# A change to a kernel

A Trainium2 kernel in raw Bass. Each change is traced through the code before it is run; then its result is given, and at the end why.

## The inputs

From the reference program:

~~~python
kernel_name = 'mk_adaln_d1_jaxref_r8_816e53'
~~~

The reference program's inputs, by name, type and shape:

~~~text
L0_attn_x: float32 [32, 256, 128]
L0_attn_W_q: float32 [128, 1024]
L0_attn_W_k: float32 [128, 1024]
L0_attn_W_v: float32 [128, 1024]
L0_attn_W_gate: float32 [128, 1024]
L0_attn_b_gate: float32 [1024]
L0_attn_W_o: float32 [1024, 128]
L0_ffn_shared_gate: float32 [256, 128]
L0_ffn_shared_up: float32 [256, 128]
L0_ffn_shared_down: float32 [128, 256]
L0_ffn_gate_w: float32 [8, 128, 256]
L0_ffn_up_w: float32 [8, 128, 256]
L0_ffn_down_w: float32 [8, 256, 128]
L0_ffn_router_w: float32 [8, 128]
L0_ffn_routing_bias: float32 [8]
L0_c: float32 [32, 128]
L0_wmod: float32 [128, 768]
~~~

## The kernel

This version passes the check below. Parts that the changes do not touch are left out, as marked.

~~~python
import math
import concourse.bass as bass
from concourse import mybir
from contextlib import ExitStack
B, T, D = 32, 256, 128
HEADS, DK = 16, 64
P = 128
PAIRS = HEADS * DK // P
CHUNKS = T // P
TILES = B * T // P
E, TOP = 8, 2
I = 256
IT = I // P
NE = E + 1
STEP = 512
ST = STEP // P
STEPS = B * T // STEP
SLICE = E * 2 * I // B
EPS = 1e-5
GATE_FLOOR = 0.25
W_ORDER = (2, 0, 1, 3)
GROWTH_MAX = 1e30
GROWTH_CAP = 1e31
def block_kernel(nc, x, W_q, W_k, W_v, W_gate, b_gate, W_o, shared_gate, shared_up, shared_down,
                 gate_w, up_w, down_w, router_w, routing_bias, c, wmod, out):
    f32, f32r, i32, u32 = mybir.dt.float32, mybir.dt.float32r, mybir.dt.int32, mybir.dt.uint32
    ALU, ACT = mybir.AluOpType, mybir.ActivationFunctionType
# ... lines 28 to 30 left out
    ctx = ExitStack()
    with ctx:
        def sb(name, shape, dt=f32):
            return ctx.enter_context(nc.sbuf_tensor(name, shape, dt))
        def sem(name):
            return ctx.enter_context(nc.semaphore(name))
        gate_rows_dram = nc.dram_tensor("gate_rows_dram", [B, 2, D], f32, kind="Internal").ap()
# ... lines 38 to 42 left out
        down = sb("down", [P, NE, IT, D])
        wo = sb("wo", [P, PAIRS, D])
        ga_all = sb("ga_all", [P, B, D])
        gb_all = sb("gb_all", [P, B, D])
        ident = sb("ident", [P, P])
        cap = sb("cap", [P, P])
        causal = sb("causal", [P, P])
        mod = sb("mod", [P, 4, B])
        half_bg = sb("half_bg", [P, PAIRS])
        neg_bg = sb("neg_bg", [P, PAIRS])
        bgT = sb("bgT", [P, PAIRS])
        rwT = sb("rwT", [P, E])
        rbias = sb("rbias", [P, E])
# ... lines 56 to 62 left out
        rows8 = sb("rows8", [E, 2, P])
        shared = sb("shared", [P, 4608])
        w_in = shared[:, 0:4 * HEADS * DK].rearrange("p (m n) -> p m n", m=4)
        shared_gu_in = shared[:, 4096:4608]
# ... lines 67 to 83 left out
        ex = sb("ex", [P, 2, T])
        ga_t = sb("ga_t", [P, 2, T])
        gi_t = sb("gi_t", [P, 2, T])
        F = sb("F", [P, 2, T])
        G = sb("G", [P, 2, T])
        kt = sb("kt", [P, 2, T])
        qz = sb("qz", [P, 2, CHUNKS, 2, P])
        kx = sb("kx", [P, 2, P])
        A = sb("A", [P, 2, 2, 3, P])
        y_sb = sb("y_sb", [P, CHUNKS, D])
        grown = sb("grown", [P, 2])
        lg = sb("lg", [P, ST, E])
        inv_e = sb("inv_e", [P, ST, E])
# ... lines 97 to 113 left out
        table = sb("table", [P, 1])
        flag_p = sb("flag_p", [P, 1])
        ones = sb("ones", [P, 1])
        flag = sb("flag", [1, 1], i32)
        reverse = sb("reverse", [P, P])
        band = sb("band", [P, P + DK])
        banks = [ctx.enter_context(nc.psum_tensor(f"bank{n}", [P, 512], f32)) for n in range(8)]
        QK, Z, SD, SX, O, M = banks[0:2], banks[2], banks[3:5], banks[5], banks[6], banks[7]
        V = M
        Y = SX
        GU, DN, M2, R = [banks[0:2], banks[2:4]], banks[4:6], banks[6], banks[7]
        s_c, s_wmod, s_rows, s_x, s_sh_in, s_misc, s_gu_in = (sem(n) for n in (
            "c_loaded", "wmod_loaded", "rows_loaded", "x_loaded", "shared_expert_loaded", "misc_loaded", "gu_loaded"))
        s_x_next, s_x_rest = sem("x_next_loaded"), sem("x_rest_loaded")
        s_ident, s_const = sem("ident_ready"), sem("consts_ready")
        s_ce, s_cs, s_cT_ps, s_cT = sem("c_exp"), sem("c_silu"), sem("cT_psum"), sem("cT_ready")
# ... lines 130 to 132 left out
        s_rows_ps, s_rowsT = sem("rows_psum"), sem("rowsT_ready")
# ... lines 134 to 139 left out
        s_dve = sem("vector_step")
        s_pool = sem("pool_step")
        s_mv, s_rs, s_xn, s_T, s_hf, s_hl = (sem(n) for n in (
            "moments_ready", "rstd_ready", "xn_ready", "xT_psum", "h_ready", "h_split"))
        s_z, s_qk, s_te, s_a, s_kt, s_qt, s_kx = (sem(n) for n in (
            "z_psum", "qk_psum", "tanh_exp", "gates_ready", "k_scaled", "q_scaled", "k_across"))
        s_sd, s_sx, s_am, s_ax, s_av, s_o = (sem(n) for n in (
            "diag_psum", "across_psum", "diag_masked", "across_copied", "o_psum", "o_copied"))
        s_vp, s_v, s_y, s_ys, s_xu = (sem(n) for n in (
            "v_psum", "v_copied", "y_psum", "y_copied", "x_updated"))
        s_fg, s_th, s_at = sem("products_scanned"), sem("tanh_ready"), sem("gate_ready")
        s_xn2, s_mv2, s_rs2, s_T2, s_hf2, s_hl2 = (sem(n) for n in (
            "xn2_ready", "moments2_ready", "rstd2_ready", "xT2_psum", "h2_ready", "h2_split"))
        s_r, s_lg, s_le, s_wt = sem("router_psum"), sem("logits_ready"), sem("logits_exp"), sem("weights_ready")
        s_g, s_u, s_silu, s_act = sem("gate_psum"), sem("up_psum"), sem("silu_ready"), sem("act_ready")
        s_dn, s_cb, s_add, s_fin, s_out = (sem(n) for n in (
            "down_psum", "down_scaled", "expert_added", "x_final", "out_stored"))
        s_gflag, s_fps, s_flag = sem("growth_flag"), sem("flag_psum"), sem("flag_ready")
# ... lines 158 to 162 left out
        def growing(eng):
            eng.wait_ge(s_flag, 1)
            return eng.If(eng.value_load(flag[0:1, 0:1], min_val=0, max_val=1) > 0)
        def not_growing(eng):
            return eng.If(eng.value_load(flag[0:1, 0:1], min_val=0, max_val=1) < 1)
        block = ctx.enter_context(nc.Block())
        @block.sync
        def _(sp):
# ... lines 171 to 173 left out
            for m, w in ((2, W_gate), (0, W_q)):
                sp.dma_start(w_in[:, m, :], w).then_inc(s_w_in[m], 16)
            sp.dma_start(rows8[:, 0, :], b_gate.rearrange("(g p) -> g p", p=P)).then_inc(s_rows, 16)
            sp.dma_start(rows8[:, 1, :], router_w).then_inc(s_rows, 16)
            for m, w in ((1, W_k), (3, W_v)):
                sp.dma_start(w_in[:, m, :], w).then_inc(s_w_in[m], 16)
            sp.dma_start(xs[:, 2:4, :], x_tiles[:, 2:4, :]).then_inc(s_x_next, 16)
            sp.dma_start(ga_all[:, 0:2, :], shared_gate.rearrange("(i p) h -> p i h", p=P)).then_inc(s_sh_in, 16)
            sp.dma_start(ga_all[:, 2:4, :], shared_up.rearrange("(i p) h -> p i h", p=P)).then_inc(s_sh_in, 16)
            sp.dma_start(ga_all[:, 4:6, :].rearrange("p i h -> p (i h)"), shared_down).then_inc(s_sh_in, 16)
            sp.dma_start(wo[:, :, :], W_o.rearrange("(g p) d -> p g d", p=P)).then_inc(s_wo, 16)
            sp.dma_start(xs[:, 4:TILES, :], x_tiles[:, 4:TILES, :]).then_inc(s_x_rest, 16)
# ... lines 186 to 189 left out
            def load_gates(k, gates, signal):
                rows = gate_rows_dram[:, k, :].rearrange("(a b) d -> a b d", a=1)
                sp.dma_start(gates[:, :, :], rows.broadcast_to([P, B, D])).then_inc(signal, 16)
            load_gates(0, ga_all, s_ga)
            stage = gu_in.rearrange("p (e m n) -> p e m n", e=E, m=2)
# ... lines 195 to 197 left out
            sp.dma_start(down[:, 1:NE, :, :].rearrange("p e i d -> p (e i) d"),
                         down_w.rearrange("e (i p) d -> p (e i) d", p=P)).then_inc(s_misc, 16)
            sp.dma_start(rbias[:, :], routing_bias.rearrange("(a e) -> a e", a=1).broadcast_to([P, E])).then_inc(s_misc, 16)
            sp.wait_ge(s_gusplit, B)
            load_gates(1, gb_all, s_gb)
# ... lines 203 to 209 left out
        @block.gpsimd
        def _(pool):
            g = nc.gpsimd
            for credited in (s_sx, s_ys, s_am, s_ax, s_o, s_xu, s_fin, s_cb, s_add, s_fo):
                pool.sem_inc(credited, 1)
            g.memset(ident[:, :], 0.0).then_inc(s_pool, 1)
            g.memset(causal[:, :], 1.0).then_inc(s_pool, 1)
            pool.wait_ge(s_pool, 2)
            g.affine_select(out=ident[:, :], in_=ident[:, :], compare_op=ALU.not_equal, fill=1.0,
                            base=0, pattern=[[-1, P]], channel_multiplier=1).then_inc(s_ident, 1)
            g.affine_select(out=causal[:, :], in_=causal[:, :], compare_op=ALU.is_ge, fill=0.0,
                            base=0, pattern=[[1, P]], channel_multiplier=-1).then_inc(s_const, 1)
            g.iota(iota8[:, :], pattern=[[1, E]], base=0, channel_multiplier=0,
                   allow_small_or_imprecise_dtypes=True).then_inc(s_const, 1)
            g.memset(qz[:, :, :, :, :], 0.0).then_inc(s_const, 1)
            g.memset(A[:, :, :, :, :], 0.0).then_inc(s_const, 1)
            g.memset(neg_half[:, :], -0.5).then_inc(s_pool, 1)
            g.memset(ones[:, :], 1.0).then_inc(s_pool, 1)
            g.memset(inv_e[:, :, :], math.exp(-1.0)).then_inc(s_pool, 1)
            g.memset(cap[:, :], GROWTH_CAP).then_inc(s_const, 1)
            g.memset(grown[:, :], 0.0).then_inc(s_const, 1)
            pool.wait_ge(s_pool, 5)
            def alone(semaphore, count):
                count = count if isinstance(count, int) else pool.to_reg(count)
                pool.wait_ge(s_ident, 1)
                pool.wait_ge(semaphore, count)
            def inverse_std(moments, n_tiles, count, signal):
                alone(moments, count)
                g.tensor_scalar(veps[:, 0:n_tiles], mv[:, 0:n_tiles, 1], EPS, None, ALU.add).then_inc(s_veps, 1)
                pool.wait_ge(s_veps, count if moments is s_mv else count + B)
                g.tensor_tensor(rstd[:, 0:n_tiles], veps[:, 0:n_tiles], neg_half[:, 0:n_tiles], ALU.pow).then_inc(signal, 1)
            def gates(n, par):
                alone(s_th, n)
                g.tensor_scalar(ga_t[:, par, :], th[:, par, :], 0.5, 0.5, ALU.mult, ALU.add).then_inc(s_at, 1)
                alone(s_te, n)
                g.tensor_scalar(gi_t[:, par, :], ex[:, par, :], 1.0, 1.0, ALU.mult, ALU.add).then_inc(s_a, 1)
            def body(b, last):
                for p in range(1, PAIRS + 1):
                    if not (last and p >= PAIRS - 1):
                        gates(b * PAIRS + p + 2, (p + 1) % 2)
                    if p == 2 and not last:
                        inverse_std(s_mv, CHUNKS, b + 2, s_rs)
                if not last:
                    update_x(b)
            def update_x(b):
                pool.wait_ge(s_ys, b + 2)
                pool.wait_ge(s_ga, 16)
                gate = ga_all[:, ds(b, 1), :].broadcast_to([P, CHUNKS, D])
                g.tensor_tensor(y_sb[:, :, :], y_sb[:, :, :], gate, ALU.mult).then_inc(s_pool, 1)
                pool.wait_ge(s_pool, b + 6)
                rows = xs[:, ds(b * CHUNKS, CHUNKS), :]
                g.tensor_tensor(rows, rows, y_sb[:, :, :], ALU.add).then_inc(s_xu, 1)
            inverse_std(s_mv, CHUNKS, 1, s_rs)
            gates(1, 0)
            gates(2, 1)
            with pool.Fori(0, B - 1) as b:
                body(b, False)
            body(B - 1, True)
            with growing(pool):
# ... lines 269 to 272 left out
                for h in range(2):
                    half = reverse[:, h * DK:(h + 1) * DK]
                    g.affine_select(out=half, in_=half, compare_op=ALU.not_equal, fill=1.0,
                                    base=-((h + 1) * DK - 1), pattern=[[1, DK]], channel_multiplier=1).then_inc(s_fc, 1)
                    column = (h + 1) * DK - 1
                    pool.wait_ge(s_fc, 2 * h + 3)
                    g.memset(band[h * DK:(h + 1) * DK, column:column + 1], 1.0).then_inc(s_fc, 1)
                    pool.wait_ge(s_fc, 2 * h + 4)
                with pool.Fori(0, B) as b:
# ... lines 282 to 285 left out
            def logits_exp(n):
                pool.wait_ge(s_lg, n)
                g.tensor_tensor(lg_e[:, :, :], inv_e[:, :, :], lg[:, :, :], ALU.pow).then_inc(s_le, 1)
# ... lines 289 to 293 left out
            def expert_step(j, last):
# ... lines 295 to 305 left out
                a4 = acc[:, :, :].rearrange("p (b a) d -> p b a d", a=CHUNKS)
                g.tensor_tensor(a4, a4, gate, ALU.mult).then_inc(s_pool, 1)
                pool.wait_ge(s_pool, j + B + 6)
                rows = xs[:, ds(j * ST, ST), :]
                g.tensor_tensor(rows, rows, acc[:, :, :], ALU.add).then_inc(s_fin, 1)
            with pool.Fori(0, STEPS - 1) as j:
                expert_step(j, False)
            expert_step(STEPS - 1, True)
        @block.scalar
        def _(sc):
            a = nc.scalar
            sc.wait_ge(s_c, 16)
            a.activation(c_e[:, :], c_in[:, :], ACT.Exp, scale=-1.0).then_inc(s_ce, 1)
            def modulate(shift, b):
                return mod[:, shift + 1, ds(b, 1)], mod[:, shift, ds(b, 1)]
            def tanh_exp(n, p, par):
                sc.wait_ge(s_z, n)
                a.activation(th[:, par, :], Z[:, 0:T], ACT.Tanh, scale=0.5, bias=half_bg[:, p:p + 1]).then_inc(s_th, 1)
                a.activation(ex[:, par, :], Z[:, 0:T], ACT.Exp, scale=-1.0, bias=neg_bg[:, p:p + 1]).then_inc(s_te, 1)
            def copy_v(n, half, chunk):
                sc.wait_ge(s_vp, n)
                a.activation(v_sb[:, chunk, half * 512:(half + 1) * 512], V[:, :], ACT.Copy).then_inc(s_v, 1)
            def h_attention(b, n):
                sc.wait_ge(s_T, n)
                scale, shift = modulate(0, b)
                a.activation(h_full[:, 0:T], M[:, 0:T], ACT.Identity, scale=scale, bias=shift).then_inc(s_hf, 1)
            def copy_o(n, p):
                sc.wait_ge(s_av, n)
                a.activation(oT[:, p, :], O[:, 0:T], ACT.Copy).then_inc(s_o, 1)
            for k, m in enumerate(W_ORDER):
                if k == 1:
                    sc.wait_ge(s_rowsT, 1)
                    a.activation(half_bg[:, :], bgT[:, :], ACT.Copy, scale=0.5)
                    a.activation(neg_bg[:, :], bgT[:, :], ACT.Copy, scale=-1.0).then_inc(s_const, 1)
                if k == 2:
                    sc.wait_ge(s_mod, 1)
                    h_attention(0, 1)
                sc.wait_ge(s_w_in[m], 16)
                a.activation(w_hi[:, m, :], w_in[:, m, :], ACT.Copy).then_inc(s_whi, 1)
            sc.wait_ge(s_const, 7)
            def body(b, last):
                for p in range(PAIRS):
                    n = b * PAIRS + p + 1
                    more = not (last and p == PAIRS - 1)
                    if more:
                        tanh_exp(n + 1, (p + 1) % PAIRS, (p + 1) % 2)
                    if p < 2:
                        copy_v(b * 4 + 3 + p, 1, p)
                    if p == 6 and not last:
                        h_attention(b + 1, b + 2)
                    if p == 7 and not last:
                        copy_v(b * 4 + 5, 0, 0)
                    sc.wait_ge(s_sx, n + 1)
                    a.activation(A[:, p % 2, :, 1, :], SX[:, 0:2 * P].rearrange("p (h t) -> p h t", h=2),
                                 ACT.Copy).then_inc(s_ax, 1)
                    if p > 0:
                        copy_o(n - 1, p - 1)
                if not last:
                    copy_v(b * 4 + 6, 0, 1)
                copy_o(b * PAIRS + PAIRS, PAIRS - 1)
                sc.wait_ge(s_y, b + 1)
                sc.wait_ge(s_xu, b + 1)
                a.activation(y_sb[:, :, :], Y[:, 0:CHUNKS * D].rearrange("p (c d) -> p c d", c=CHUNKS),
                             ACT.Copy).then_inc(s_ys, 1)
            tanh_exp(1, 0, 0)
            copy_v(1, 0, 0)
# ... lines 372 to 375 left out
            with growing(sc):
                with sc.Fori(0, B) as b:
                    sc.wait_ge(s_fT, b + 1)
                    scale, shift = modulate(0, b)
                    a.activation(h_full[:, 0:T], M[:, 0:T], ACT.Identity, scale=scale, bias=shift).then_inc(s_fh, 1)
                    with sc.Fori(0, PAIRS) as p:
                        sc.wait_ge(s_fp, b * PAIRS + p + 1)
                        a.activation(seq_a, QK[1][:, 0:T], ACT.Tanh, scale=0.5, bias=half_bg[:, ds(p, 1)]).then_inc(s_fa, 1)
            def h_experts(j, n):
                sc.wait_ge(s_T2, n)
                for k in range(STEP // T):
                    scale, shift = modulate(2, j * (STEP // T) + k)
                    ins = a.activation(h_full[:, k * T:(k + 1) * T], M2[:, k * T:(k + 1) * T], ACT.Identity,
                                       scale=scale, bias=shift)
                ins.then_inc(s_hf2, 1)
            def silus(j, e):
                for i in range(IT):
                    u = j * NE * IT + e * IT + i + 1
                    sc.wait_ge(s_g, u)
                    a.activation(silu[:, i, :], GU[i][0][:, :], ACT.Silu).then_inc(s_silu, 1)
            def scale_down(j, e):
                sc.wait_ge(s_dn, j * NE + e + 1)
                bank = DN[e % 2][:, :].rearrange("p (n d) -> p n d", n=ST)
                if e == 0:
                    sc.wait_ge(s_fin, j + 1)
                    a.activation(acc[:, :, :], bank, ACT.Copy).then_inc(s_cb, 1)
                    return
                if e == 1:
# ... lines 404 to 409 left out
            def expert_step(j, last):
                silus(j, 0)
                for e in range(1, NE):
                    silus(j, e)
                    if e == 5 and not last:
                        h_experts(j + 1, j + 2)
                    scale_down(j, e - 1)
                scale_down(j, NE - 1)
# ... lines 418 to 423 left out
        def _(dve):
            v = nc.vector
            own = [0]
            def then(ins):
                own[0] += 1
                ins.then_inc(s_dve, 1)
                dve.wait_ge(s_dve, own[0])
            def alone(semaphore, count):
                count = count if isinstance(count, int) else dve.to_reg(count)
                dve.wait_ge(s_ident, 1)
                dve.wait_ge(semaphore, count)
            def moments(tile0, n_tiles, base, signal):
                for n in range(n_tiles):
                    rows = xs[:, ds(tile0 + n, 1), :].rearrange("p a d -> p (a d)")
                    st = v.bn_stats(stats[:, n, :], rows)
                st.then_inc(s_st, 1)
                alone(s_st, base)
                for n in range(n_tiles):
                    ag = v.bn_aggr(mv[:, n, :], stats[:, n, :])
                ag.then_inc(signal, 1)
            def normalise(tile0, n_tiles, ready, count, signal):
                dve.wait_ge(ready, count)
                for n in range(n_tiles):
                    rows = xs[:, ds(tile0 + n, 1), :].rearrange("p a d -> p (a d)")
                    ins = v.tensor_scalar(xn[:, n, :], rows, mv[:, n, 0:1], rstd[:, n:n + 1], ALU.subtract, ALU.mult)
                ins.then_inc(signal, 1)
            def split_h(width, ready, count, signal):
                dve.wait_ge(ready, count)
                v.tensor_copy(h_hi[:, 0:width], h_full[:, 0:width]).then_inc(s_hh, 1)
                dve.wait_ge(s_hh, count if ready is s_hf else count + B)
                v.tensor_tensor(h_lo[:, 0:width], h_full[:, 0:width], h_hi[:, 0:width].bitcast(f32),
                                ALU.subtract).then_inc(signal, 1)
            dve.wait_ge(s_ce, 1)
            then(v.tensor_scalar(c_e[:, :], c_e[:, :], 1.0, None, ALU.add))
            then(v.reciprocal(c_s[:, :], c_e[:, :]))
            v.tensor_tensor(c_s[:, :], c_s[:, :], c_in[:, :], ALU.mult).then_inc(s_cs, 1)
            dve.wait_ge(s_cT_ps, 1)
            v.tensor_copy(cT[:, :], QK[0][:, 0:B]).then_inc(s_cT, 1)
            dve.wait_ge(s_x, 16)
            moments(0, CHUNKS, 1, s_mv)
            normalise(0, CHUNKS, s_rs, 1, s_xn)
            dve.wait_ge(s_mod_ps, 1)
            for k in range(4):
                ps = QK[1][:, k * B:(k + 1) * B]
                last = v.tensor_scalar(mod[:, k, :], ps, float(k % 2), None, ALU.add)
            last.then_inc(s_mod, 1)
            dve.wait_ge(s_rows_ps, 1)
            v.tensor_copy(bgT[:, :], SD[0][:, 0:PAIRS]).then_inc(s_rowsT, 1)
            v.tensor_copy(rwT[:, :], SD[0][:, PAIRS:PAIRS + E]).then_inc(s_rowsT, 1)
            def low_weights(k):
                m = W_ORDER[k]
                dve.wait_ge(s_whi, k + 1)
                v.tensor_tensor(w_lo[:, m, :], w_in[:, m, :], w_hi[:, m, :].bitcast(f32), ALU.subtract).then_inc(s_wsplit, 1)
            low_weights(0)
            low_weights(1)
# ... lines 479 to 483 left out
            then(v.tensor_scalar(gsign[:, :, :], gp, 0.0, 2.0, ALU.is_ge, ALU.mult))
            then(v.tensor_scalar(grow[:, :, :], gp, -1.0, GATE_FLOOR, ALU.mult, ALU.max))
            then(v.tensor_tensor(grow[:, :, :], gp, grow[:, :, :], ALU.max))
            v.scalar_tensor_tensor(grow[:, :, :].rearrange("b k d -> b (k d)"), gsign[:, :, :].rearrange("b k d -> b (k d)"),
                                   -1.0, grow[:, :, :].rearrange("b k d -> b (k d)"), ALU.add, ALU.mult).then_inc(s_grow, 1)
            dve.wait_ge(s_sh_ps, 1)
            v.tensor_copy(shared_gu_in, SX[:, :])
            dve.wait_ge(s_sh_ps, 2)
            v.tensor_copy(down[:, 0, :, :].rearrange("p i d -> p (i d)"), O[:, 0:I]).then_inc(s_sh, 1)
            hi_flat, lo_flat = (w[:, :, :, :].rearrange("p e m n -> p (e m n)") for w in (gu_hi, gu_lo))
            def split_experts(first, raw, count):
                cols = ds(first, raw.shape[1])
                v.tensor_copy(hi_flat[:, cols], raw).then_inc(s_guhi, 1)
                dve.wait_ge(s_guhi, count)
                v.tensor_tensor(lo_flat[:, cols], raw, hi_flat[:, cols].bitcast(f32), ALU.subtract).then_inc(s_gusplit, 1)
            def products(n, par):
                dve.wait_ge(s_at, n)
                for k in range(CHUNKS):
                    cols = slice(k * P, (k + 1) * P)
                    v.tensor_tensor_scan(F[:, par, cols], ga_t[:, par, cols], ga_t[:, par, cols], 1.0, ALU.mult, ALU.min)
                dve.wait_ge(s_a, n)
                for k in range(CHUNKS):
                    cols = slice(k * P, (k + 1) * P)
                    ins = v.tensor_tensor_scan(G[:, par, cols], gi_t[:, par, cols], cap[:, :], 1.0, ALU.mult, ALU.min)
                ins.then_inc(s_fg, 1)
                dve.wait_ge(s_fg, n)
                dve.wait_ge(s_qk, n)
                v.tensor_tensor(kt[:, par, :], QK[par][:, T:2 * T], G[:, par, :], ALU.mult).then_inc(s_kt, 1)
                for h in range(2):
                    rows = slice(h * DK, (h + 1) * DK)
                    ins = v.tensor_tensor(qz[rows, par, :, h, :],
                                          QK[par][rows, 0:T].rearrange("p (c t) -> p c t", c=CHUNKS),
                                          F[rows, par, :].rearrange("p (c t) -> p c t", c=CHUNKS), ALU.mult)
                ins.then_inc(s_qt, 1)
                dve.wait_ge(s_kt, n)
                v.tensor_scalar(kx[:, par, :], kt[:, par, 0:P], F[:, par, P - 1:P], None, ALU.mult).then_inc(s_kx, 1)
                ends = G[:, par, :].rearrange("p (c t) -> p c t", c=CHUNKS)[:, :, P - 1]
                v.tensor_tensor(grown[:, :], grown[:, :], ends, ALU.max).then_inc(s_gm, 1)
            def body(b, last):
                if not last:
                    moments(b * CHUNKS + CHUNKS, CHUNKS, b + 2, s_mv)
                for p in range(PAIRS):
                    n = b * PAIRS + p + 1
                    if p == 6 and not last:
                        split_h(T, s_hf, b + 2, s_hl)
                    def next_products():
                        dve.wait_ge(s_sx, n)
                        products(n + 1, (p + 1) % 2)
                    if p < PAIRS - 1:
                        next_products()
                    alone(s_sd, n)
                    dst = A[:, p % 2, :, 0:3:2, :].rearrange("p h c t -> p c h t")
                    src = SD[p % 2][:, :].rearrange("p (c h t) -> p c h t", c=CHUNKS, h=2)
                    keep = causal[:, :].bitcast(i32).rearrange("p (a e t) -> p a e t", a=1, e=1).broadcast_to([P, CHUNKS, 2, P])
                    v.copy_predicated(dst, keep, src).then_inc(s_am, 1)
                    if p == PAIRS - 1:
                        if not last:
                            next_products()
                        dve.wait_ge(s_gu_in, 32)
                        split_experts(b * SLICE + 2 * I, gu_in[:, ds(b * SLICE, SLICE)], b + 1)
                        if last:
                            split_experts(0, shared_gu_in, B + 1)
                    if p == 4 and not last:
                        dve.wait_ge(s_x_rest, 16)
                        normalise(b * CHUNKS + CHUNKS, CHUNKS, s_rs, b + 2, s_xn)
            dve.wait_ge(s_const, 7)
            products(1, 0)
            dve.wait_ge(s_sh, 1)
            dve.wait_ge(s_x_next, 16)
            with dve.Fori(0, B - 1) as b:
                body(b, False)
            body(B - 1, True)
            dve.wait_ge(s_gm, B * PAIRS)
            v.tensor_tensor(flag_p[:, :], grown[:, 0:1], grown[:, 1:2], ALU.max).then_inc(s_gm, 1)
            dve.wait_ge(s_gm, B * PAIRS + 1)
            v.tensor_scalar(flag_p[:, :], flag_p[:, :], GROWTH_MAX, None, ALU.is_ge).then_inc(s_gflag, 1)
            dve.wait_ge(s_fps, 1)
            v.tensor_scalar(flag[:, :], Z[0:1, 0:1], 1.0, None, ALU.min).then_inc(s_flag, 1)
            with growing(dve):
                dve.wait_ge(s_xr, 16)
                dve.wait_ge(s_fc, 6)
                v.memset(kx[:, 0, :], 0.0).then_inc(s_fz, 1)
                with dve.Fori(0, B) as b:
                    for n in range(CHUNKS):
# ... lines 568 to 575 left out
                    with dve.Fori(0, PAIRS) as p:
# ... lines 577 to 579 left out
                        dve.wait_ge(s_fp, n)
                        v.tensor_copy(seq_qk, QK[0][:, :]).then_inc(s_fq, 1)
                        dve.wait_ge(s_fa, n)
                        v.tensor_copy(seq_v, QK[1][:, T:2 * T]).then_inc(s_fq, 1)
                        v.tensor_scalar(seq_a, seq_a, 0.5, 0.5, ALU.mult, ALU.add).then_inc(s_fq, 1)
                        with dve.Fori(0, DK) as i:
                            m = (b * PAIRS + p) * DK + i + 1
# ... lines 587 to 591 left out
                            dve.wait_ge(s_fb, m)
                            v.tensor_tensor(seq_kv, V[:, 0:T], seq_qk[:, T:2 * T], ALU.mult).then_inc(s_fv, 1)
                            dve.wait_ge(s_fv, m * 2 - 1)
                            v.tensor_tensor_scan(seq_S, seq_a, seq_kv, 0.0, ALU.mult, ALU.add).then_inc(s_fv, 1)
# ... lines 596 to 610 left out
            def gate_times_up(j, e, i):
                u = j * NE * IT + e * IT + i + 1
                dve.wait_ge(s_silu, u)
                dve.wait_ge(s_u, u)
                v.tensor_tensor(act[:, e % 2, i, :], GU[i][1][:, :], silu[:, i, :], ALU.mult).then_inc(s_act, 1)
            def logits(n):
                dve.wait_ge(s_r, n)
                v.tensor_tensor(lg[:, :, :], R[:, 0:ST * E].rearrange("p (n e) -> p n e", n=ST),
                                rbias[:, :].rearrange("p (a e) -> p a e", a=1).broadcast_to([P, ST, E]), ALU.add).then_inc(s_lg, 1)
            def routed(j, count):
                alone(s_rt, j * 8 + count)
            def route_sigmoid(j):
                dve.wait_ge(s_le, j + 1)
                v.tensor_scalar(lg_1[:, :, :], lg_e[:, :, :], 1.0, 1.0, ALU.mult, ALU.add).then_inc(s_rt, 1)
                routed(j, 1)
                v.reciprocal(pr[:, :, :], lg_1[:, :, :]).then_inc(s_rt, 1)
                routed(j, 2)
                for n in range(ST):
                    ins = v.max(top[:, n, :], pr[:, n, :])
                ins.then_inc(s_rt, 1)
            def route_choice(j):
                routed(j, 3)
                for n in range(ST):
                    ins = v.max_index(top_i[:, n, :], top[:, n, :], pr[:, n, :])
                v.tensor_tensor(tsum[:, :], top[:, :, 0], top[:, :, 1], ALU.add).then_inc(s_rt, 1)
            def route_scores(j):
                routed(j, 4)
                v.tensor_copy(top_f[:, :, :], top_i[:, :, 0:TOP])
                v.reciprocal(trec[:, :], tsum[:, :]).then_inc(s_rt, 1)
                routed(j, 5)
                for t in range(TOP):
                    v.tensor_tensor(pick[:, t, :, :], iota8[:, :].rearrange("p (a e) -> p a e", a=1).broadcast_to([P, ST, E]),
                                    top_f[:, :, t:t + 1].broadcast_to([P, ST, E]), ALU.is_equal)
                v.tensor_tensor(score[:, :, :], top[:, :, 0:TOP],
                                trec[:, :].rearrange("p (n a) -> p n a", a=1).broadcast_to([P, ST, TOP]), ALU.mult).then_inc(s_rt, 1)
            def route_weights(j):
                routed(j, 6)
                for t in range(TOP):
                    ins = v.tensor_tensor(pick[:, t, :, :], pick[:, t, :, :],
                                          score[:, :, t:t + 1].broadcast_to([P, ST, E]), ALU.mult)
                    ins.then_inc(s_rt, 1)
                routed(j, 8)
                dve.wait_ge(s_cb, j * NE + 1)
                v.tensor_tensor(wts[:, :, :], pick[:, 0, :, :], pick[:, 1, :, :], ALU.add).then_inc(s_wt, 1)
# ... lines 655 to 677 left out
        def _(pe):
            t = nc.tensor
            def transpose(dst, src, n):
                return t.transpose(dst, src, ident[0:n, 0:n])
            def three_passes(dst, hi, lo, m_hi, m_lo):
                t.matmul(dst, hi, m_hi, start=True, stop=False)
                t.matmul(dst, hi, m_lo, start=False, stop=False)
                return t.matmul(dst, lo, m_hi, start=False, stop=True)
            wmod_sb = gb_all[:, 0:6, :]
            pe.wait_ge(s_ident, 1)
            pe.wait_ge(s_cs, 1)
            transpose(QK[0][:, 0:B], c_s[:, :], B).then_inc(s_cT_ps, 1)
            pe.wait_ge(s_cT, 1)
            pe.wait_ge(s_wmod, 16)
            for k, m in enumerate((0, 1, 3, 4)):
                last = t.matmul(QK[1][:, k * B:(k + 1) * B], wmod_sb[:, m, :], cT[:, :], start=True, stop=True)
            last.then_inc(s_mod_ps, 1)
            for k, m in enumerate((2, 5)):
                last = t.matmul(O[0:B, k * D:(k + 1) * D], cT[:, :], wmod_sb[:, m, :], start=True, stop=True)
            last.then_inc(s_grow_ps, 1)
            pe.wait_ge(s_rows, 32)
            transpose(SD[0][:, 0:PAIRS], rows8[:, 0, :], E)
            transpose(SD[0][:, PAIRS:PAIRS + E], rows8[:, 1, :], E).then_inc(s_rows_ps, 1)
            def xn_transposed(bank, n_tiles, ready, count, signal):
                pe.wait_ge(ready, count)
                for n in range(n_tiles):
                    last = transpose(bank[:, n * P:(n + 1) * P], xn[:, n, :], P)
                last.then_inc(signal, 1)
            def project_z(p):
                cols = slice(p * P, (p + 1) * P)
                three_passes(Z[:, 0:T], w_hi[:, 2, cols], w_lo[:, 2, cols], h_hi[:, 0:T], h_lo[:, 0:T]).then_inc(s_z, 1)
            def project_qk(p, par):
                cols = slice(p * P, (p + 1) * P)
                for m, off in ((0, 0), (1, T)):
                    last = three_passes(QK[par][:, off:off + T], w_hi[:, m, cols], w_lo[:, m, cols], h_hi[:, 0:T], h_lo[:, 0:T])
                last.then_inc(s_qk, 1)
            def values(half, chunk):
                cols, rows = slice(half * 512, (half + 1) * 512), slice(chunk * P, (chunk + 1) * P)
                t.matmul(V[:, :], h_hi[:, rows], w_hi[:, 3, cols], start=True, stop=False)
                t.matmul(V[:, :], h_hi[:, rows], w_lo[:, 3, cols], start=False, stop=False)
                t.matmul(V[:, :], h_lo[:, rows], w_hi[:, 3, cols], start=False, stop=True).then_inc(s_vp, 1)
            def scores(n, par):
                pe.wait_ge(s_kt, n)
                pe.wait_ge(s_qt, n)
                for k in range(CHUNKS):
                    last = t.matmul(SD[par][:, k * 2 * P:(k + 1) * 2 * P], kt[:, par, k * P:(k + 1) * P],
                                    qz[:, par, k, :, :].rearrange("p h t -> p (h t)"), start=True, stop=True)
                last.then_inc(s_sd, 1)
                pe.wait_ge(s_kx, n)
                pe.wait_ge(s_ax, n)
                t.matmul(SX[:, 0:2 * P], kx[:, par, :], qz[:, par, 1, :, :].rearrange("p h t -> p (h t)"),
                         start=True, stop=True).then_inc(s_sx, 1)
            def attend(n, p, par):
                pe.wait_ge(s_am, n + 1)
                pe.wait_ge(s_ax, n + 1)
                pe.wait_ge(s_o, n)
                for k in range(CHUNKS):
                    for h in range(2):
                        vcols = slice((2 * p + h) * DK, (2 * p + h + 1) * DK)
                        blocks = A[:, par, h, 0:2, :] if k == 0 else A[:, par, h, 2:3, :]
                        last = t.matmul(O[h * DK:(h + 1) * DK, k * P:T], v_sb[:, k, vcols],
                                        blocks.rearrange("p c t -> p (c t)"), start=(k == 0), stop=(k == CHUNKS - 1))
                last.then_inc(s_av, 1)
            def output(b):
                for k in range(CHUNKS):
                    for p in range(PAIRS):
                        if k == 0 and p == PAIRS - 1:
                            pe.wait_ge(s_o, b * PAIRS + PAIRS + 1)
                        last = t.matmul(Y[:, k * D:(k + 1) * D], oT[:, p, k * P:(k + 1) * P], wo[:, p, :],
                                        start=(p == 0), stop=(p == PAIRS - 1))
                last.then_inc(s_y, 1)
            def body(b, last):
                for p in range(PAIRS):
                    n = b * PAIRS + p + 1
                    if not (last and p == PAIRS - 1):
                        pe.wait_ge(s_te, n)
                        if p == PAIRS - 1:
                            pe.wait_ge(s_hl, b + 2)
                        project_z((p + 1) % PAIRS)
                        project_qk((p + 1) % PAIRS, (p + 1) % 2)
                    if p < 2:
                        pe.wait_ge(s_v, b * 4 + 2 + p)
                        values(1, p)
                    if p == 6 and not last:
                        xn_transposed(M, CHUNKS, s_xn, b + 2, s_T)
                    if p == 7 and not last:
                        pe.wait_ge(s_v, b * 4 + 4)
                        values(0, 0)
                    if p == 0:
                        pe.wait_ge(s_ys, b + 1)
                    scores(n, p % 2)
                    if p > 0:
                        if p == 1:
                            pe.wait_ge(s_v, b * 4 + 2)
                        if p == 5:
                            pe.wait_ge(s_v, b * 4 + 4)
                        attend(n - 1, p - 1, (p - 1) % 2)
                if not last:
                    pe.wait_ge(s_v, b * 4 + 5)
                    values(0, 1)
                attend(b * PAIRS + PAIRS, PAIRS - 1, 1)
                if last:
                    pe.wait_ge(s_gflag, 1)
                    t.matmul(Z[0:1, 0:1], flag_p[:, :], ones[:, :], start=True, stop=True).then_inc(s_fps, 1)
                output(b)
            xn_transposed(M, CHUNKS, s_xn, 1, s_T)
# ... lines 784 to 787 left out
            project_qk(0, 0)
            pe.wait_ge(s_wsplit, 4)
            values(0, 0)
            pe.wait_ge(s_sh_in, 48)
            for m in range(2):
                for i in range(IT):
                    last = transpose(SX[:, (m * IT + i) * P:(m * IT + i + 1) * P], ga_all[:, m * IT + i, :], P)
            last.then_inc(s_sh_ps, 1)
            pe.wait_ge(s_grow, 1)
            for i in range(IT):
                last = transpose(O[:, i * P:(i + 1) * P], ga_all[:, 4 + i, :], P)
            last.then_inc(s_sh_ps, 2)
            pe.wait_ge(s_v, 1)
# ... lines 801 to 806 left out
            with growing(pe):
                pe.wait_ge(s_fz, 1)
                with pe.Fori(0, B) as b:
                    xn_transposed(M, CHUNKS, s_fxn, b + 1, s_fT)
                    with pe.Fori(0, PAIRS) as p:
# ... lines 812 to 819 left out
                        with pe.Fori(0, DK) as i:
                            m = (b * PAIRS + p) * DK + i + 1
                            pe.wait_ge(s_fs, m)
                            t.matmul(V[:, 0:T], spread, seq_v, start=True, stop=True).then_inc(s_fb, 1)
                            pe.wait_ge(s_fqs, m)
                            t.matmul(O[:, 0:T], place, seq_qS, start=False, stop=False).then_inc(s_fo, 1)
                        t.matmul(O[:, 0:T], kx[:, 0, :], seq_v, start=False, stop=True).then_inc(s_fcl, 1)
                    pe.wait_ge(s_fot, b * PAIRS + PAIRS)
                    for k in range(CHUNKS):
# ... lines 829 to 834 left out
            def router(n):
                pe.wait_ge(s_hf2, n)
                for k in range(ST):
                    ins = t.matmul(R[:, k * E:(k + 1) * E], h_full[:, k * P:(k + 1) * P], rwT[:, :], start=True, stop=True)
                ins.then_inc(s_r, 1)
# ... lines 840 to 842 left out
            def gate_up(j, e):
                for i in range(IT):
                    u = j * NE * IT + e * IT + i + 1
                    cols = slice(i * P, (i + 1) * P)
                    if e > 0:
                        pe.wait_ge(s_act, u - 2)
                    for m, signal in ((0, s_g), (1, s_u)):
                        three_passes(GU[i][m][:, :], gu_hi[:, e, m, cols], gu_lo[:, e, m, cols],
                                     h_hi[:, :], h_lo[:, :]).then_inc(signal, 1)
            def down_project(j, e):
                pe.wait_ge(s_act, j * NE * IT + (e + 1) * IT)
                pe.wait_ge(s_cb, j * NE + max(e - 1, 0) + 1)
                for n in range(ST):
                    for i in range(IT):
                        last = t.matmul(DN[e % 2][:, n * D:(n + 1) * D], act[:, e % 2, i, n * P:(n + 1) * P],
                                        down[:, e, i, :], start=(i == 0), stop=(i == IT - 1))
                last.then_inc(s_dn, 1)
            def expert_step(j, last):
                pe.wait_ge(s_hl2, j + 1)
                gate_up(j, 0)
                for e in range(1, NE):
                    gate_up(j, e)
                    down_project(j, e - 1)
                    if e == 4 and not last:
                        xn_transposed(M2, ST, s_xn2, j + 2, s_T2)
                    if e == 6 and not last:
                        router(j + 2)
                down_project(j, NE - 1)
# ... lines 871 to 873 left out
_INS = ['L0_attn_x', 'L0_attn_W_q', 'L0_attn_W_k', 'L0_attn_W_v', 'L0_attn_W_gate', 'L0_attn_b_gate', 'L0_attn_W_o',
        'L0_ffn_shared_gate', 'L0_ffn_shared_up', 'L0_ffn_shared_down', 'L0_ffn_gate_w', 'L0_ffn_up_w',
        'L0_ffn_down_w', 'L0_ffn_router_w', 'L0_ffn_routing_bias', 'L0_c', 'L0_wmod']
def kernel(**inputs):
# ... lines 878 to 882 left out
    for name in _INS:
        a = _np.ascontiguousarray(inputs[name])
        arrays[f"in_{name}_dram"] = a
        args.append(nc.dram_tensor(f"in_{name}_dram", a.shape, mybir.dt.from_np(a.dtype), kind="ExternalInput").ap())
    args.append(nc.dram_tensor("out_0_dram", (B, T, D), mybir.dt.float32, kind="ExternalOutput").ap())
# ... lines 888 to 891 left out
~~~

## The check

Each version is built for the chip and then run in the instruction-level simulator with its race detector on. The run must end, and the outputs must be finite and agree with the reference within bounds. A version can fail by a data race, a semaphore race, a deadlock, NaN or inf, wrong values, a read of memory that it has not written, or a refusal by the build. The simulator fills memory that was never written with NaN and refuses most reads of bytes that still belong to an earlier tile.

## Change 1, to the kernel above

~~~diff
--- before.py
+++ after.py
@@ -46,7 +46,7 @@
         gb_all = sb("gb_all", [P, B, D])
         ident = sb("ident", [P, P])
         cap = sb("cap", [P, P])
-        causal = sb("causal", [P, P])
+        causal = sb("causal", [P, CHUNKS + 1, P])
         mod = sb("mod", [P, 4, B])
         half_bg = sb("half_bg", [P, PAIRS])
         neg_bg = sb("neg_bg", [P, PAIRS])
@@ -87,7 +87,7 @@
         F = sb("F", [P, 2, T])
         G = sb("G", [P, 2, T])
         kt = sb("kt", [P, 2, T])
-        qz = sb("qz", [P, 2, CHUNKS, 2, P])
+        qt = sb("qt", [P, 2, T])
         kx = sb("kx", [P, 2, P])
         A = sb("A", [P, 2, 2, 3, P])
         y_sb = sb("y_sb", [P, CHUNKS, D])
@@ -117,10 +117,12 @@
         flag = sb("flag", [1, 1], i32)
         reverse = sb("reverse", [P, P])
         band = sb("band", [P, P + DK])
-        banks = [ctx.enter_context(nc.psum_tensor(f"bank{n}", [P, 512], f32)) for n in range(8)]
-        QK, Z, SD, SX, O, M = banks[0:2], banks[2], banks[3:5], banks[5], banks[6], banks[7]
+        low_banks = [ctx.enter_context(nc.psum_tensor(f"bank{n}", [P, 512], f32)) for n in range(3)]
+        S = ctx.enter_context(nc.psum_tensor("head_banks", [P, 2, 512], f32))
+        banks = low_banks + [S[:, 0, :], S[:, 1, :]] + [
+            ctx.enter_context(nc.psum_tensor(f"bank{n}", [P, 512], f32)) for n in range(5, 8)]
+        QK, Z, Y, O, M = banks[0:2], banks[2], banks[5], banks[6], banks[7]
         V = M
-        Y = SX
         GU, DN, M2, R = [banks[0:2], banks[2:4]], banks[4:6], banks[6], banks[7]
         s_c, s_wmod, s_rows, s_x, s_sh_in, s_misc, s_gu_in = (sem(n) for n in (
             "c_loaded", "wmod_loaded", "rows_loaded", "x_loaded", "shared_expert_loaded", "misc_loaded", "gu_loaded"))
@@ -143,11 +145,12 @@
             "moments_ready", "rstd_ready", "xn_ready", "xT_psum", "h_ready", "h_split"))
         s_z, s_qk, s_te, s_a, s_kt, s_qt, s_kx = (sem(n) for n in (
             "z_psum", "qk_psum", "tanh_exp", "gates_ready", "k_scaled", "q_scaled", "k_across"))
-        s_sd, s_sx, s_am, s_ax, s_av, s_o = (sem(n) for n in (
-            "diag_psum", "across_psum", "diag_masked", "across_copied", "o_psum", "o_copied"))
+        s_sx, s_am, s_ax, s_av, s_o = (sem(n) for n in (
+            "scores_psum", "diag_masked", "across_copied", "o_psum", "o_copied"))
         s_vp, s_v, s_y, s_ys, s_xu = (sem(n) for n in (
             "v_psum", "v_copied", "y_psum", "y_copied", "x_updated"))
         s_fg, s_th, s_at = sem("products_scanned"), sem("tanh_ready"), sem("gate_ready")
+        s_pm = sem("second_head_masked")
         s_xn2, s_mv2, s_rs2, s_T2, s_hf2, s_hl2 = (sem(n) for n in (
             "xn2_ready", "moments2_ready", "rstd2_ready", "xT2_psum", "h2_ready", "h2_split"))
         s_r, s_lg, s_le, s_wt = sem("router_psum"), sem("logits_ready"), sem("logits_exp"), sem("weights_ready")
@@ -213,15 +216,16 @@
             for credited in (s_sx, s_ys, s_am, s_ax, s_o, s_xu, s_fin, s_cb, s_add, s_fo):
                 pool.sem_inc(credited, 1)
             g.memset(ident[:, :], 0.0).then_inc(s_pool, 1)
-            g.memset(causal[:, :], 1.0).then_inc(s_pool, 1)
+            g.memset(causal[:, :, :], 1.0).then_inc(s_pool, 1)
             pool.wait_ge(s_pool, 2)
             g.affine_select(out=ident[:, :], in_=ident[:, :], compare_op=ALU.not_equal, fill=1.0,
                             base=0, pattern=[[-1, P]], channel_multiplier=1).then_inc(s_ident, 1)
-            g.affine_select(out=causal[:, :], in_=causal[:, :], compare_op=ALU.is_ge, fill=0.0,
-                            base=0, pattern=[[1, P]], channel_multiplier=-1).then_inc(s_const, 1)
+            def causal_half(blocks):
+                return g.affine_select(out=blocks, in_=blocks, compare_op=ALU.is_ge, fill=0.0, base=0,
+                                       pattern=[[0, CHUNKS], [1, P]], channel_multiplier=-1)
+            causal_half(causal[:, 0:3:2, :]).then_inc(s_const, 1)
             g.iota(iota8[:, :], pattern=[[1, E]], base=0, channel_multiplier=0,
                    allow_small_or_imprecise_dtypes=True).then_inc(s_const, 1)
-            g.memset(qz[:, :, :, :, :], 0.0).then_inc(s_const, 1)
             g.memset(A[:, :, :, :, :], 0.0).then_inc(s_const, 1)
             g.memset(neg_half[:, :], -0.5).then_inc(s_pool, 1)
             g.memset(ones[:, :], 1.0).then_inc(s_pool, 1)
@@ -247,6 +251,7 @@
                 for p in range(1, PAIRS + 1):
                     if not (last and p >= PAIRS - 1):
                         gates(b * PAIRS + p + 2, (p + 1) % 2)
+                    mask_second_head(b * PAIRS + p, (p + 1) % 2)
                     if p == 2 and not last:
                         inverse_std(s_mv, CHUNKS, b + 2, s_rs)
                 if not last:
@@ -259,6 +264,9 @@
                 pool.wait_ge(s_pool, b + 6)
                 rows = xs[:, ds(b * CHUNKS, CHUNKS), :]
                 g.tensor_tensor(rows, rows, y_sb[:, :, :], ALU.add).then_inc(s_xu, 1)
+            def mask_second_head(n, par):
+                alone(s_ax, n + 1)
+                causal_half(A[:, par, 1, 0:3:2, :]).then_inc(s_pm, 1)
             inverse_std(s_mv, CHUNKS, 1, s_rs)
             gates(1, 0)
             gates(2, 1)
@@ -342,7 +350,7 @@
                     h_attention(0, 1)
                 sc.wait_ge(s_w_in[m], 16)
                 a.activation(w_hi[:, m, :], w_in[:, m, :], ACT.Copy).then_inc(s_whi, 1)
-            sc.wait_ge(s_const, 7)
+            sc.wait_ge(s_const, 6)
             def body(b, last):
                 for p in range(PAIRS):
                     n = b * PAIRS + p + 1
@@ -356,7 +364,7 @@
                     if p == 7 and not last:
                         copy_v(b * 4 + 5, 0, 0)
                     sc.wait_ge(s_sx, n + 1)
-                    a.activation(A[:, p % 2, :, 1, :], SX[:, 0:2 * P].rearrange("p (h t) -> p h t", h=2),
+                    a.activation(A[:, p % 2, 1, :, :], S[:, 1, 0:3 * P].rearrange("p (c t) -> p c t", c=3),
                                  ACT.Copy).then_inc(s_ax, 1)
                     if p > 0:
                         copy_o(n - 1, p - 1)
@@ -468,8 +476,8 @@
                 last = v.tensor_scalar(mod[:, k, :], ps, float(k % 2), None, ALU.add)
             last.then_inc(s_mod, 1)
             dve.wait_ge(s_rows_ps, 1)
-            v.tensor_copy(bgT[:, :], SD[0][:, 0:PAIRS]).then_inc(s_rowsT, 1)
-            v.tensor_copy(rwT[:, :], SD[0][:, PAIRS:PAIRS + E]).then_inc(s_rowsT, 1)
+            v.tensor_copy(bgT[:, :], S[:, 0, 0:PAIRS]).then_inc(s_rowsT, 1)
+            v.tensor_copy(rwT[:, :], S[:, 0, PAIRS:PAIRS + E]).then_inc(s_rowsT, 1)
             def low_weights(k):
                 m = W_ORDER[k]
                 dve.wait_ge(s_whi, k + 1)
@@ -487,7 +495,7 @@
             v.scalar_tensor_tensor(grow[:, :, :].rearrange("b k d -> b (k d)"), gsign[:, :, :].rearrange("b k d -> b (k d)"),
                                    -1.0, grow[:, :, :].rearrange("b k d -> b (k d)"), ALU.add, ALU.mult).then_inc(s_grow, 1)
             dve.wait_ge(s_sh_ps, 1)
-            v.tensor_copy(shared_gu_in, SX[:, :])
+            v.tensor_copy(shared_gu_in, Y[:, :])
             dve.wait_ge(s_sh_ps, 2)
             v.tensor_copy(down[:, 0, :, :].rearrange("p i d -> p (i d)"), O[:, 0:I]).then_inc(s_sh, 1)
             hi_flat, lo_flat = (w[:, :, :, :].rearrange("p e m n -> p (e m n)") for w in (gu_hi, gu_lo))
@@ -509,12 +517,7 @@
                 dve.wait_ge(s_fg, n)
                 dve.wait_ge(s_qk, n)
                 v.tensor_tensor(kt[:, par, :], QK[par][:, T:2 * T], G[:, par, :], ALU.mult).then_inc(s_kt, 1)
-                for h in range(2):
-                    rows = slice(h * DK, (h + 1) * DK)
-                    ins = v.tensor_tensor(qz[rows, par, :, h, :],
-                                          QK[par][rows, 0:T].rearrange("p (c t) -> p c t", c=CHUNKS),
-                                          F[rows, par, :].rearrange("p (c t) -> p c t", c=CHUNKS), ALU.mult)
-                ins.then_inc(s_qt, 1)
+                v.tensor_tensor(qt[:, par, :], QK[par][:, 0:T], F[:, par, :], ALU.mult).then_inc(s_qt, 1)
                 dve.wait_ge(s_kt, n)
                 v.tensor_scalar(kx[:, par, :], kt[:, par, 0:P], F[:, par, P - 1:P], None, ALU.mult).then_inc(s_kx, 1)
                 ends = G[:, par, :].rearrange("p (c t) -> p c t", c=CHUNKS)[:, :, P - 1]
@@ -531,11 +534,10 @@
                         products(n + 1, (p + 1) % 2)
                     if p < PAIRS - 1:
                         next_products()
-                    alone(s_sd, n)
-                    dst = A[:, p % 2, :, 0:3:2, :].rearrange("p h c t -> p c h t")
-                    src = SD[p % 2][:, :].rearrange("p (c h t) -> p c h t", c=CHUNKS, h=2)
-                    keep = causal[:, :].bitcast(i32).rearrange("p (a e t) -> p a e t", a=1, e=1).broadcast_to([P, CHUNKS, 2, P])
-                    v.copy_predicated(dst, keep, src).then_inc(s_am, 1)
+                    alone(s_sx, n + 1)
+                    v.copy_predicated(A[:, p % 2, 0, :, :].rearrange("p c t -> p (c t)"),
+                                      causal[:, :, :].bitcast(i32).rearrange("p c t -> p (c t)"),
+                                      S[:, 0, 0:3 * P]).then_inc(s_am, 1)
                     if p == PAIRS - 1:
                         if not last:
                             next_products()
@@ -546,7 +548,7 @@
                     if p == 4 and not last:
                         dve.wait_ge(s_x_rest, 16)
                         normalise(b * CHUNKS + CHUNKS, CHUNKS, s_rs, b + 2, s_xn)
-            dve.wait_ge(s_const, 7)
+            dve.wait_ge(s_const, 6)
             products(1, 0)
             dve.wait_ge(s_sh, 1)
             dve.wait_ge(s_x_next, 16)
@@ -696,8 +698,8 @@
                 last = t.matmul(O[0:B, k * D:(k + 1) * D], cT[:, :], wmod_sb[:, m, :], start=True, stop=True)
             last.then_inc(s_grow_ps, 1)
             pe.wait_ge(s_rows, 32)
-            transpose(SD[0][:, 0:PAIRS], rows8[:, 0, :], E)
-            transpose(SD[0][:, PAIRS:PAIRS + E], rows8[:, 1, :], E).then_inc(s_rows_ps, 1)
+            transpose(S[:, 0, 0:PAIRS], rows8[:, 0, :], E)
+            transpose(S[:, 0, PAIRS:PAIRS + E], rows8[:, 1, :], E).then_inc(s_rows_ps, 1)
             def xn_transposed(bank, n_tiles, ready, count, signal):
                 pe.wait_ge(ready, count)
                 for n in range(n_tiles):
@@ -719,17 +721,19 @@
             def scores(n, par):
                 pe.wait_ge(s_kt, n)
                 pe.wait_ge(s_qt, n)
-                for k in range(CHUNKS):
-                    last = t.matmul(SD[par][:, k * 2 * P:(k + 1) * 2 * P], kt[:, par, k * P:(k + 1) * P],
-                                    qz[:, par, k, :, :].rearrange("p h t -> p (h t)"), start=True, stop=True)
-                last.then_inc(s_sd, 1)
+                pe.wait_ge(s_am, n)
+                pe.wait_ge(s_ax, n)
                 pe.wait_ge(s_kx, n)
-                pe.wait_ge(s_ax, n)
-                t.matmul(SX[:, 0:2 * P], kx[:, par, :], qz[:, par, 1, :, :].rearrange("p h t -> p (h t)"),
-                         start=True, stop=True).then_inc(s_sx, 1)
+                blocks = ((kt[:, par, 0:P], qt[:, par, 0:P]), (kx[:, par, :], qt[:, par, P:T]),
+                          (kt[:, par, P:T], qt[:, par, P:T]))
+                for c, (keys, queries) in enumerate(blocks):
+                    for h in range(2):
+                        rows = slice(h * DK, (h + 1) * DK)
+                        last = t.matmul(S[:, h, c * P:(c + 1) * P], keys[rows, :], queries[rows, :], start=True, stop=True)
+                last.then_inc(s_sx, 1)
             def attend(n, p, par):
                 pe.wait_ge(s_am, n + 1)
-                pe.wait_ge(s_ax, n + 1)
+                pe.wait_ge(s_pm, n)
                 pe.wait_ge(s_o, n)
                 for k in range(CHUNKS):
                     for h in range(2):
@@ -739,6 +743,7 @@
                                         blocks.rearrange("p c t -> p (c t)"), start=(k == 0), stop=(k == CHUNKS - 1))
                 last.then_inc(s_av, 1)
             def output(b):
+                pe.wait_ge(s_ys, b + 1)
                 for k in range(CHUNKS):
                     for p in range(PAIRS):
                         if k == 0 and p == PAIRS - 1:
@@ -763,8 +768,6 @@
                     if p == 7 and not last:
                         pe.wait_ge(s_v, b * 4 + 4)
                         values(0, 0)
-                    if p == 0:
-                        pe.wait_ge(s_ys, b + 1)
                     scores(n, p % 2)
                     if p > 0:
                         if p == 1:
@@ -791,7 +794,7 @@
             pe.wait_ge(s_sh_in, 48)
             for m in range(2):
                 for i in range(IT):
-                    last = transpose(SX[:, (m * IT + i) * P:(m * IT + i + 1) * P], ga_all[:, m * IT + i, :], P)
+                    last = transpose(Y[:, (m * IT + i) * P:(m * IT + i + 1) * P], ga_all[:, m * IT + i, :], P)
             last.then_inc(s_sh_ps, 1)
             pe.wait_ge(s_grow, 1)
             for i in range(IT):
~~~

### Trace

Step 1. The hunks in order.
- `causal` grows from [P, P] to [P, 3, P].
- `qz` [P,2,2,2,P] becomes `qt` [P,2,T].
- Banks 3 and 4 become one PSUM tensor `S` [P, 2, 512]. `SD` and `SX` go, and `Y` is `banks[5]`.
- `s_sd` goes. `s_sx` now means all scores. `s_pm` is new.
- Pool: `causal` memset over three blocks, `causal_half` on blocks 0 and 2, no `qz` memset, and a new `mask_second_head` in `body`, placed after `gates`.
- ACT: waits `s_const` 6 and copies S[:,1,0:384] into A[:,par,1].
- DVE: set-up reads move to `S` and `Y`, there is a single `qt` multiply, and `copy_predicated` covers head 0 only.
- PE: set-up transposes move, `scores` issues six matmuls on 64-row halves, `attend` waits on `s_pm` instead of `s_ax`, and the `s_ys` wait moves into `output`.

Step 2. Space and names. `causal` adds 1024 bytes a partition. `qz` was 2·2·2·128·4 = 4096 bytes and `qt` is 2·256·4 = 2048, so SBUF shrinks by 1024. PSUM is 3 + 2 + 3 = 8 banks. `banks[3]` is the view `S[:, 0, :]`; `GU[i][m][:, :]` and `DN[e % 2][:, n * D:(n + 1) * D]` slice it as [P, 512], as the code already does with the view `w_in`. Each score output is 128 floats within one bank.

Step 3. Constants. Do the new `s_const` counts match? Pool increments for `causal`, `iota8`, `A`, `cap` and `grown`, which is five, and ACT adds one with `neg_bg`. The total is 6, as both waits say. `s_pool` still reaches 5 from ident, causal, neg_half, ones and inv_e. `causal_half(causal[:, 0:3:2, :])` follows `pool.wait_ge(s_pool, 2)`, and block 1 keeps 1.0.

Step 4. Score arithmetic. Block 0 is kt chunk 0 with qt chunk 0, block 1 is kx with qt chunk 1, and block 2 is chunk 1 with itself. `attend` uses A blocks 0:2 for k = 0 over columns 0:T and block 2 for k = 1 over P:T, so the layout agrees. The two 64-row halves are different row tiles; the Trainium skill's PSUM page warns that different row tiles must not write one bank at the same time. Head 0 writes bank 3 and head 1 writes bank 4, so that rule is kept.

Step 5. Is `S`, now single-buffered, overwritten too early? `scores(n)` waits `s_am` ≥ n and `s_ax` ≥ n. Each has one credit, so both waits mean that pair n−1 has been copied out. For n = 1 the credits suffice; for n = 5 four real copies are needed. DVE and ACT wait `s_sx` ≥ n + 1, which with the credit means scores(n). Bank 3 in the set-up is read by DVE before `products(1, 0)`, which raises the `s_kt` that scores(1) needs. The reuse is ordered.

Step 6. Reuse of `A`. Head 0: DVE writes pair n after scores(n), which PE issues after attend(n−2). The TensorE page says matmuls complete in program order. Head 1: ACT writes pair n after `copy_o` of n−2, which waited `s_av`. Pool masks after `s_ax` ≥ n + 1, and `attend` waits `s_pm` ≥ n; `s_pm` has no credit and one increment per pair. Entries of head 0 that the mask skips stay at the memset zero. `mask_second_head(b * PAIRS + p, (p + 1) % 2)` with p = 1 is pair 1 and slot 0; with p = 8 it is pair 8 and slot 1. Indices and slots match.

Step 7. Can Pool always reach its mask? Pool's order in `body` for trip p is `gates(b * PAIRS + p + 2, ...)`, then the mask of pair b·8 + p. So mask(n) stands behind gates(n + 2), which begins with `alone(s_th, n)` called with n + 2. With b = 0:
- p = 1: gates(3), then mask(1).
- p = 4: gates(6), then mask(4).
- p = 8: gates(10), then mask(8).

`s_th` = 3 comes from `tanh_exp(3, ...)`, which ACT runs in its iteration n = 2 after `s_z` ≥ 3. PE raises that in its iteration n = 2 through `project_z`, ahead of `scores(2)` and `attend(1)`. So attend(1) waits on work issued before it. In general, attend(n) for n up to 7 runs in PE iteration n + 1, after z(n + 2). Mid-body, nothing is circular.

Step 8. The end of the body. Attend(8) is not in the next iteration: PE runs `attend(b * PAIRS + PAIRS, PAIRS - 1, 1)` after the p loop and before `output(b)`. How many z products have been issued then? `tanh_exp(1, 0, 0)` consumes z(1), which is pair 0, and PE iteration n issues z(n + 1). Iteration n = 8 issues z(9), pair 0 of batch 1. z(10) is issued in batch 1, p = 0, where `project_z((p + 1) % PAIRS)` is pair 1. One set-up product is forced by the pairing of biases: z(2) is pair 1 and is issued at p = 0. The left-out set-up lines cannot supply z(10).

Step 9. Following the waits:
- PE at attend(8): `pe.wait_ge(s_pm, n)` with n = 8.
- Pool has raised `s_pm` to 7 and stands at gates(10), on `s_th` ≥ 10. The guard `not (last and p >= PAIRS - 1)` is true because batch 0 is not last.
- `s_th` = 10 needs ACT's `tanh_exp(10, ...)`, in its batch 1, p = 0, on `s_z` ≥ 10.
- z(10) stands behind attend(8) on PE's own queue.

ACT cannot get there either: `copy_o(b * PAIRS + PAIRS, PAIRS - 1)` at the end of batch 0 waits `s_av` ≥ 8, which attend(8) raises. No other instruction increments `s_pm` or `s_th` in printed code. The cycle PE → Pool → ACT → PE closes whatever the timing.

Step 10. Did the old code have this cycle? Its attend(8) waited `s_am` and `s_ax`, raised by DVE's mask(8) and ACT's copy(8). DVE masks pair 8 at p = 7 before `next_products`, and ACT's copy precedes `copy_o`. Neither waited on gates(10), so Pool could stay blocked there harmlessly. The new mask puts Pool on the path to attend.

Step 11. The remaining places. `output(b)` waits `s_ys` ≥ b + 1 before writing `Y`, and the scores no longer use that bank, so dropping the p = 0 wait is sound. `copy_predicated` has one PSUM input and an SBUF mask. Pool touches `A` in SBUF only. The left-out `growing` lines come after the point of the stop.

Step 12. The layout, counts and reuse close. One fault stands, certain on every schedule and met at the end of batch 0: attend(8) needs mask(8), queued behind gates(10), which needs a projection queued behind attend(8). Nothing printed fails before that. The forecast is a hang.

Verdict before the run: it deadlocks (chance of passing: 3 in 100).

### Result

The version deadlocked.

~~~text
DeadlockException: Deadlock detected!
simulate(): machine quiescent with 11 timeline(s) still parked — deadlock:
  Core 0: ACT waits for PE, PE waits for PL, PL waits for ACT.
  The program has branches, so an instruction said to be still to come may never run.
  Core 0: ACT is stuck at I-690 (Activation, kernel.py:342): o_psum (Sem158) is 7 and must be >= 8. PE I-2106 (Matmult, kernel.py:742) adds 1 on each pass of its loop, and PE is stuck in that loop at I-2310; 15 more instructions would add to it.
  Core 0: PE is stuck at I-2310 (EventSemaphore, just before kernel.py:742): second_head_masked (Sem168) is 7 and must be >= 8. PL I-182 (TensorScalarAffineSelect, kernel.py:224) adds 1 on each pass of its loop, and PL is stuck in that loop at I-260; 15 more instructions would add to it.
  Core 0: PL is stuck at I-260 (TensorScalarPtr, kernel.py:247): tanh_ready (Sem166) is 9 and must be >= 10. ACT I-586 (Activation, kernel.py:331) adds 1 on each pass of its loop, and ACT
~~~

## Trying a fix

Steps 7 to 9 found it: `o_psum` is 7 of 8 for `copy_o(8)`, `second_head_masked` 7 of 8 for `attend(8)`, and `tanh_ready` 9 of 10 for `gates(10)`. The last line, PL's, is cut. The repair puts each mask ahead of the gates.

~~~diff
--- before.py
+++ after.py
@@ -250,7 +250,7 @@
             def body(b, last):
                 for p in range(1, PAIRS + 1):
+                    mask_second_head(b * PAIRS + p, (p + 1) % 2)
                     if not (last and p >= PAIRS - 1):
                         gates(b * PAIRS + p + 2, (p + 1) % 2)
-                    mask_second_head(b * PAIRS + p, (p + 1) % 2)
                     if p == 2 and not last:
                         inverse_std(s_mv, CHUNKS, b + 2, s_rs)
~~~

Mask(n) now waits only for ACT's copy(n), which ACT issues before `tanh_exp(n + 2)`, so it cannot delay gates(n + 2) in a circle. Scores(n) need gates(n), issued two trips earlier, or in the set-up. Counts, slots and space stay the same. The remaining risk is a fault beyond pair 8 that the hang hid, in `update_x`, in the two-row-tile scores or in left-out lines; the printed waits show none. Chance of passing: 86 in 100.

The patched version passed the check.

The run confirms that the simulated program now ends with right outputs; the patched version was not run on a chip. It cures the fault and keeps the whole change. On Pool, gates(n + 2) now comes after mask(n). "Mask(n) now waits only for ACT's copy(n)" is too narrow: `alone` also has `pool.wait_ge(s_ident, 1)`, met since the set-up, and on Pool's queue mask(n) still stands behind gates(n + 1), which for n = 1 is in the set-up. That is harmless, since PE issues z(n + 1) before attend(n): z(9) comes before attend(8).

## Why change 1 failed

The rule comes from the code: waits in one engine's program order that close a cycle across queues never end. Before the change, attend waited on `s_am` and `s_ax`, which DVE and ACT raise, so a Pool blocked at gates(10) did not hold up attend(8). A chip would hang as well (not run): the PSUM page calls the ScalarE and GpSimd queues strict FIFO and says that matmuls start and complete in program order.

The trace in hindsight. Steps 8 and 9 decided it, and they hold. Step 8's "One set-up product is forced by the pairing of biases" is an inference about left-out set-up lines, namely that z(1) is issued there; the observed tanh_ready of 9 fits it. Step 10 rightly names what protected the old kernel. The pass of the patched version, in the simulator, fits the closings of steps 2 to 6 and 11, since the patch only moves the mask call that step 6 quotes and leaves their other lines alone.

To carry over. When an engine that runs ahead on preparatory work also gets a step that the current pair's consumer waits for, check for every pair, the one at a batch's end included, whether the preparation queued before that step needs work issued after that consumer.
